# A change to a kernel

A Trainium2 kernel in raw Bass. Each change is traced through the code before it is run; then its result is given, and at the end why.

## The inputs

From the reference program:

~~~python
kernel_name = 'mk_xattn_ffn_d1_seqx_r4_cf50e4'
~~~

The reference program's inputs, by name, type and shape:

~~~text
x: float32 [2, 1024, 256]
ctx_1024: float32 [2, 77, 256]
mask_1xSxS2_ff0: float32 [1, 1024, 77]
L0_xattn_kernel_q: float32 [256, 256]
L0_xattn_bias_q: float32 [256]
L0_xattn_kernel_k: float32 [256, 256]
L0_xattn_bias_k: float32 [256]
L0_xattn_kernel_v: float32 [256, 256]
L0_xattn_bias_v: float32 [256]
L0_ffn_gate_w: float32 [256, 32]
L0_ffn_shared_gate_w: float32 [256, 512]
L0_ffn_shared_up_w: float32 [256, 512]
L0_ffn_shared_down_w: float32 [512, 256]
L0_ffn_routed_gate_w: float32 [32, 256, 512]
L0_ffn_routed_up_w: float32 [32, 256, 512]
L0_ffn_routed_down_w: float32 [32, 512, 256]
~~~

## The kernel

This version passes the check below.

~~~python
from contextlib import ExitStack
import concourse.bass as bass
from concourse import mybir
ALU = mybir.AluOpType
ACT = mybir.ActivationFunctionType
AX = mybir.AxisListType
F32 = mybir.dt.float32
BF16 = mybir.dt.bfloat16
I32 = mybir.dt.int32
U32 = mybir.dt.uint32
P = 128
def build_cross_attention_moe(nc, x, ctx_in, mask, wq, bq, wk, bk, wv, bv, gate_w,
                              sh_gate_w, sh_up_w, sh_down_w, ex_gate_w, ex_up_w, ex_down_w, out):
    B, S, D = x.shape
    KV = ctx_in.shape[1]
    NE = gate_w.shape[1]
    FF = sh_gate_w.shape[1]
    T = B * S
    NT = T // P
    NTB = S // P
    NU = NT // 2
    KD = D // P
    KF = FF // P
    GT = 512
    NG = T // GT
    HALVES = 2
    LW = P // HALVES
    MAX_CHUNKS = NE + (T - NE) // LW
    MAX_PAIRS = (MAX_CHUNKS + 1) // 2
    FH, DH = FF // HALVES, D // HALVES
    RING = 8
    SORTED_RING = 4
    EPS = 1e-5
    SCALE = float(D) ** -0.5
    LOG_LW = LW.bit_length() - 1
    assert D == 256 and KD == 2 and GT == 4 * P and NE % RING == 0 and FF == 512
    assert 2 * MAX_PAIRS < P
    x_t = x.rearrange("b s d -> (b s) d").rearrange("(i p) d -> p i d", p=P)
    out_t = out.rearrange("b s d -> (b s) d").rearrange("(i p) d -> p i d", p=P)
    sorted_rows = nc.dram_tensor("sorted_rows", [T, D], F32, kind="Internal").ap()
    sorted_t = sorted_rows.rearrange("(i p) d -> p i d", p=P)
    slot_rows = nc.dram_tensor("slot_rows", [2 * MAX_PAIRS * LW, D], F32, kind="Internal").ap()
    slot_c = slot_rows.rearrange("(c t) (a d) -> c a t d", t=LW, a=HALVES)
    with ExitStack() as st:
        def sb(name, shape, dt=F32):
            return st.enter_context(nc.sbuf_tensor(name, shape, dt))
        def sem(name):
            return st.enter_context(nc.semaphore(name))
        bank = [st.enter_context(nc.psum_tensor(f"bank{i}", [P, 512], F32)) for i in range(8)]
        ident = sb("ident", [P, P])
        before = sb("before", [P, P], BF16)
        ones_bf = sb("ones_bf", [P, P], BF16)
        ones_row = sb("ones_row", [1, 2 * P])
        ones_scan = sb("ones_scan", [P, NE * NT])
        iota_row = sb("iota_row", [P, P])
        iota_p = sb("iota_p", [P, 1])
        power = sb("power", [P, NT])
        zeros = sb("zeros", [P, 1, D])
        h_place = sb("h_place", [P, 2 * KF * GT])
        taken = [0]
        def carve(parts, *shape):
            n = 1
            for s_ in shape:
                n *= s_
            a = taken[0]
            taken[0] += n
            assert taken[0] <= 2 * KF * GT
            view = h_place[0:parts, a:a + n]
            if len(shape) == 2:
                view = view.rearrange("p (a b) -> p a b", a=shape[0])
            return view
        h_s = h_place[:].rearrange("p (g m t) -> p g m t", g=2, m=KF)
        wq_sb = carve(P, KD, D)
        wk_sb = carve(P, KD, D)
        wv_sb = carve(P, KD, D)
        ctx_sb = carve(KV, B, D)
        ctxT = carve(P, KD, B * KV)
        wqT = carve(P, KD, D)
        kT = carve(P, KD, B * KV)
        bq_wide = carve(P, KD, P)
        mask_sb = carve(P, NTB, KV)
        bq_row = sb("bq_row", [1, D])
        bk_row = sb("bk_row", [1, D])
        bv_row = sb("bv_row", [1, D])
        v_sb = sb("v_sb", [KV, B, D])
        qk = sb("qk", [P, KD, B * KV])
        bias_k = sb("bias_k", [P, B * KV])
        mask_b = sb("mask_b", [P, B, NTB, KV])
        x1 = sb("x1", [P, NT, D])
        xs_flat = sb("xs_flat", [P, KD * (T + LW)])
        xn = xs_flat[:, 0:NT * D].rearrange("p (i d) -> p i d", i=NT)
        xsT = xs_flat[:].rearrange("p (k t) -> p k t", k=KD)
        pairT = sb("pairT", [P, 2, 2, KD, P])
        tot_first = pairT[:].rearrange("p a b c d -> p (a b c d)").rearrange("p (w e i) -> p w e i", w=2, e=NE)
        tot, first = tot_first[:, 0], tot_first[:, 1]
        probs = sb("probs", [P, 6, KV])
        pT = sb("pT", [KV, 2, 2, P])
        stats1 = sb("stats1", [P, NT, 6])
        stats2 = sb("stats2", [P, NT, 6])
        mv1 = sb("mv1", [P, NT, 2])
        mv2 = sb("mv2", [P, NT, 2])
        var1 = sb("var1", [P, NT])
        var2 = sb("var2", [P, NT])
        rstd1 = sb("rstd1", [P, NT])
        shift1 = sb("shift1", [P, NT])
        rstd2 = sb("rstd2", [P, NT])
        nmax = sb("nmax", [P, NT])
        psum_p = sb("psum_p", [P, NT])
        rsum = sb("rsum", [P, NT])
        xnT = sb("xnT", [P, KD, T])
        gate_sb = sb("gate_sb", [P, KD, NE])
        top8 = sb("top8", [P, NT, 8])
        idx8 = sb("idx8", [P, NT, 8], U32)
        half_tanh = sb("half_tanh", [P, NT])
        score = sb("score", [P, NT])
        expert_f = sb("expert_f", [P, NT])
        onehot = sb("onehot", [P, NT, NE], BF16)
        place = mask_b[:].rearrange("p b i k -> p (b i k)")[:, 0:NT * NE].rearrange("p (i e) -> p i e", i=NT)
        pos_f = sb("pos_f", [P, NT])
        pos = sb("pos", [P, NT], I32)
        count_f = sb("count_f", [P, NE])
        chunk_i = sb("chunk_i", [P, NE], I32)
        chunk_f = sb("chunk_f", [P, NE])
        chunk_cum = sb("chunk_cum", [P, NE])
        adjust = sb("adjust", [P, NE])
        padding = sb("padding", [P, NE])
        slot_f = sb("slot_f", [P, NT])
        slot_i = sb("slot_i", [P, NT], I32)
        done_before = sb("done_before", [P, NE])
        begin_f = sb("begin_f", [P, 1])
        begin = sb("begin", [1, P], I32)
        chunk_first = sb("chunk_first", [1, NE], I32)
        pair_f = sb("pair_f", [1, 2])
        pair_n = sb("pair_n", [1, 2], I32)
        chunk_end = sb("chunk_end", [1, NE], I32)
        shg = sb("shg", [P, KD, FF])
        shu = sb("shu", [P, KD, FF])
        shd = sb("shd", [P, KF, D])
        ring_gu = sb("ring_gu", [P, RING, 2, KD, FF])
        ring_d = sb("ring_d", [P, RING, KF, D])
        taken[0] = 0
        x_c = carve(P, KD, LW)
        h_r = carve(P, FH)
        hT = carve(P, KF // HALVES, P)
        y_c = carve(P, 2, DH)
        y_t = xn
        sorted_own = sb("sorted_own", [P, 4, D])
        sorted_pair = [sorted_own[:, 0:2], sorted_own[:, 2:4]] + [
            pairT[:, b].rearrange("p j k c -> p (j k c)").rearrange("p (t d) -> p t d", t=2) for b in (0, 1)]
        x_in = [sem(f"x_in{g}") for g in range(4)]
        ctx_q_in = sem("ctx_q_in")
        k_bias_in = sem("k_bias_in")
        v_in = sem("v_in")
        mask_in = sem("mask_in")
        gate_in = sem("gate_in")
        shared_in = sem("shared_in")
        gu_in = [sem(f"gu_in{s}") for s in range(RING)]
        d_in = [sem(f"d_in{s}") for s in range(RING)]
        zeros_out = sem("zeros_out")
        scattered = sem("scattered")
        sorted_in = [sem(f"sorted_in{g}") for g in range(SORTED_RING)]
        y_stored = [sem(f"y_stored{q}") for q in (0, 1)]
        y_in = [sem(f"y_in{u}") for u in range(NU)]
        out_done = sem("out_done")
        pool_step = sem("pool_step")
        dve_step = sem("dve_step")
        consts = sem("consts")
        prep_pe = sem("prep_pe")
        prep_act = sem("prep_act")
        prep_dve = sem("prep_dve")
        ln1_stats = sem("ln1_stats")
        rstd1_ready = sem("rstd1_ready")
        xn_ready = sem("xn_ready")
        tA = sem("tA")
        pairT_ready = sem("pairT_ready")
        logits_ready = sem("logits_ready")
        s_ready = sem("s_ready")
        p_ready = sem("p_ready")
        tP = sem("tP")
        pT_ready = sem("pT_ready")
        av_ready = sem("av_ready")
        x1_ready = sem("x1_ready")
        ln2_stats = sem("ln2_stats")
        rstd2_ready = sem("rstd2_ready")
        xn2_ready = sem("xn2_ready")
        tE = sem("tE")
        xnT_ready = sem("xnT_ready")
        gate_ready = sem("gate_ready")
        top_ready = sem("top_ready")
        tanh_ready = sem("tanh_ready")
        score_ready = sem("score_ready")
        xs_ready = sem("xs_ready")
        onehot_ready = sem("onehot_ready")
        ranks_ready = sem("ranks_ready")
        pos_ready = sem("pos_ready")
        slot_ready = sem("slot_ready")
        begin_done = sem("begin_done")
        tX = sem("tX")
        xsT_ready = sem("xsT_ready")
        table_ready = sem("table_ready")
        sh_gu = sem("sh_gu")
        sh_tanh = sem("sh_tanh")
        sh_h = sem("sh_h")
        sh_down = sem("sh_down")
        residual_ready = sem("residual_ready")
        x_ready = sem("x_ready")
        g_done = sem("g_done")
        u_done = sem("u_done")
        silu_done = sem("silu_done")
        h_ready = sem("h_ready")
        hT_done = sem("hT_done")
        hT_ready = sem("hT_ready")
        down_done = sem("down_done")
        y_ready = sem("y_ready")
        sum_ready = sem("sum_ready")
        pool_waited = sem("pool_waited")
        PARTS = "p (t n) -> p t n"
        FLAT = "p a b -> p (a b)"
        FREE1 = 1
        EARLY_PARTS = {7: (0,), 8: (1,), 9: (2,), 10: (3, 4), 11: (5,), 12: (6,), 13: (7,)}
        def shared_banks(n):
            return (bank[6], bank[7]) if n < 2 * KF else (bank[n % 2], bank[2 + n % 2])
        def pair_count(eng):
            return eng.value_load(pair_n[0:1, 0:1], min_val=NE // 2, max_val=MAX_PAIRS)
        block = st.enter_context(nc.Block())
        @block.sync
        def _(sp):
            def load_expert(e, s):
                sp.dma_start(ring_gu[:, s, 0], ex_gate_w[bass.ds(e, 1)].rearrange("a (k p) f -> p (a k) f", p=P)).then_inc(gu_in[s], 16)
                sp.dma_start(ring_gu[:, s, 1], ex_up_w[bass.ds(e, 1)].rearrange("a (k p) f -> p (a k) f", p=P)).then_inc(gu_in[s], 16)
                sp.dma_start(ring_d[:, s], ex_down_w[bass.ds(e, 1)].rearrange("a (m p) d -> p (a m) d", p=P)).then_inc(d_in[s], 16)
            def load_rows(dst, src, done):
                sp.dma_start(dst, src.rearrange("(k p) d -> p k d", p=P)).then_inc(done, 16)
            def load_bias(dst, src, done):
                sp.dma_start(dst[:], src.rearrange("(a d) -> a d", a=1)).then_inc(done, 16)
            sp.dma_start(ctx_sb, ctx_in.rearrange("b k d -> k b d")).then_inc(ctx_q_in, 16)
            load_rows(wq_sb, wq, ctx_q_in)
            load_rows(wk_sb, wk, k_bias_in)
            load_bias(bk_row, bk, k_bias_in)
            load_bias(bq_row, bq, k_bias_in)
            sp.dma_start(x1[:, 0:4], x_t[:, 0:4]).then_inc(x_in[0], 16)
            load_rows(wv_sb, wv, v_in)
            load_bias(bv_row, bv, v_in)
            sp.dma_start(mask_sb, mask[0].rearrange("(i p) k -> p i k", p=P)).then_inc(mask_in, 16)
            for g in range(1, 4):
                sp.dma_start(x1[:, 4 * g:4 * g + 4], x_t[:, 4 * g:4 * g + 4]).then_inc(x_in[g], 16)
            sp.dma_start(gate_sb[:], gate_w.rearrange("(k p) e -> p k e", p=P)).then_inc(gate_in, 16)
            sp.dma_start(shg[:], sh_gate_w.rearrange("(k p) f -> p k f", p=P)).then_inc(shared_in, 16)
            sp.dma_start(shu[:], sh_up_w.rearrange("(k p) f -> p k f", p=P)).then_inc(shared_in, 16)
            sp.dma_start(shd[:], sh_down_w.rearrange("(m p) d -> p m d", p=P)).then_inc(shared_in, 16)
            for s in range(RING):
                load_expert(s, s)
            sp.wait_ge(scattered, 16 * NT)
            sp.wait_ge(slot_ready, 2)
            for u in range(NU):
                b = u % SORTED_RING
                if u >= SORTED_RING:
                    sp.wait_ge(tX, u - SORTED_RING + 1)
                sp.dma_start(sorted_pair[b], sorted_t[:, 2 * u:2 * u + 2]).then_inc(sorted_in[b], 16)
            sp.wait_ge(table_ready, 2)
            with sp.Fori(0, NE // RING - 1) as it:
                for s in range(RING):
                    e = RING * it + s
                    end = sp.value_load(chunk_end[0:1, bass.ds(e, 1)], min_val=1, max_val=MAX_CHUNKS)
                    sp.wait_ge(down_done, HALVES * end)
                    load_expert(e + RING, s)
            for u in range(NU):
                sp.wait_ge(sum_ready, u + 1)
                sp.dma_start(out_t[:, 2 * u:2 * u + 2], x1[:, 2 * u:2 * u + 2]).then_inc(out_done, 16)
            sp.wait_ge(out_done, 16 * NU)
        @block.gpsimd
        def _(pool):
            steps = [0]
            def step(ins):
                steps[0] += 1
                ins.then_inc(pool_step, 1)
                pool.wait_ge(pool_step, steps[0])
            g_ = nc.gpsimd
            step(g_.memset(ident[:], 0.0))
            g_.affine_select(out=ident[:], in_=ident[:], compare_op=ALU.not_equal, fill=1.0, base=0,
                             pattern=[[-1, P]], channel_multiplier=1).then_inc(consts, 1)
            g_.memset(ones_row[:], 1.0).then_inc(consts, 1)
            g_.memset(power[:], -0.5).then_inc(consts, 1)
            step(g_.memset(zeros[:], 0.0))
            g_.dma_start(slot_rows[NE * LW:].rearrange("(p r) d -> p r d", p=P),
                         zeros[:].to_broadcast([P, (2 * MAX_PAIRS - NE) * LW // P, D])).then_inc(zeros_out, 16)
            pool.wait_ge(consts, 3)
            for g in range(4):
                a = 4 * g
                pool.wait_ge(ln1_stats, 4 * g + 4)
                step(g_.tensor_scalar(var1[:, a:a + 4], mv1[:, a:a + 4, 1], EPS, None, ALU.add))
                step(g_.tensor_tensor(rstd1[:, a:a + 4], var1[:, a:a + 4], power[:, 0:4], ALU.pow))
                step(g_.tensor_tensor(shift1[:, a:a + 4], mv1[:, a:a + 4, 0], rstd1[:, a:a + 4], ALU.mult))
                g_.tensor_scalar(shift1[:, a:a + 4], shift1[:, a:a + 4], -1.0, None, ALU.mult).then_inc(rstd1_ready, 1)
            g_.memset(ones_bf[:], 1.0).then_inc(consts, 1)
            step(g_.memset(before[:], 0.0))
            g_.affine_select(out=before[:], in_=before[:], compare_op=ALU.is_ge, fill=1.0, base=0,
                             pattern=[[-1, P]], channel_multiplier=1).then_inc(consts, 1)
            g_.iota(iota_row[:], pattern=[[1, P]], base=0, channel_multiplier=0,
                    allow_small_or_imprecise_dtypes=True).then_inc(consts, 1)
            g_.iota(iota_p[:], pattern=[[0, 1]], base=0, channel_multiplier=1,
                    allow_small_or_imprecise_dtypes=True).then_inc(consts, 1)
            g_.memset(ones_scan[:], 1.0).then_inc(consts, 1)
            def rstd_2(u):
                a = 2 * u
                pool.wait_ge(ln2_stats, 2 * u + 2)
                step(g_.tensor_scalar(var2[:, a:a + 2], mv2[:, a:a + 2, 1], EPS, None, ALU.add))
                g_.tensor_tensor(rstd2[:, a:a + 2], var2[:, a:a + 2], power[:, 0:2], ALU.pow).then_inc(rstd2_ready, 1)
            def scores(u):
                a = 2 * u
                pool.wait_ge(tanh_ready, u + 1)
                g_.tensor_scalar(score[:, a:a + 2], half_tanh[:, a:a + 2], 0.5, 0.5, ALU.mult, ALU.add).then_inc(score_ready, 1)
            for t in range(4, NU + 7):
                if 0 <= t - 4 < NU:
                    rstd_2(t - 4)
                if 0 <= t - 7 < NU:
                    scores(t - 7)
            pool.wait_ge(xs_ready, NT)
            pool.wait_ge(pos_ready, 1)
            for i in range(NT):
                g_.indirect_dma_start(
                    out=sorted_rows, out_offset=bass.IndirectOffsetOnAxis(ap=pos[:, i:i + 1], axis=0),
                    in_=xn[:, i, :], in_offset=None).then_inc(scattered, 16)
            pool.wait_ge(scattered, 16 * NT)
            g_.memset(xsT[:, :, T:T + LW], 0.0).then_inc(xsT_ready, 1)
            pool.wait_ge(table_ready, 2)
            pairs = pair_count(pool)
            for q in (0, 1):
                pool.wait_ge(y_stored[q], 16 * pairs)
            pool.sem_inc(pool_waited, 1)
            for i in range(NT):
                g_.indirect_dma_start(
                    out=y_t[:, i, :], out_offset=None, in_=slot_rows,
                    in_offset=bass.IndirectOffsetOnAxis(ap=slot_i[:, i:i + 1], axis=0)).then_inc(y_in[i // 2], 16)
        @block.vector
        def _(dve):
            v = nc.vector
            steps = [0]
            def step(ins):
                steps[0] += 1
                ins.then_inc(dve_step, 1)
                dve.wait_ge(dve_step, steps[0])
            def layer_stats(u, stats, mv, done):
                a = 2 * u
                steps[0] += 1
                v.bn_stats(stats[:, a], x1[:, a]).then_inc(dve_step, 1)
                step(v.bn_stats(stats[:, a + 1], x1[:, a + 1]))
                for i in (a, a + 1):
                    v.bn_aggr(mv[:, i], stats[:, i]).then_inc(done, 1)
            def stage_mask(u):
                a = 2 * u
                dve.wait_ge(logits_ready, u + 1)
                c = 2 * (u % 3)
                if u >= 3:
                    dve.wait_ge(tP, u - 2)
                step(v.tensor_tensor(probs[:, c:c + 2], bank[1][:, 0:2 * KV].rearrange(PARTS, t=2),
                                     mask_b[:, a // NTB, a % NTB:a % NTB + 2], ALU.add))
                v.tensor_reduce(nmax[:, a:a + 2], probs[:, c:c + 2], AX.X, ALU.max, negate=True).then_inc(s_ready, 1)
            def stage_x1(u):
                a = 2 * u
                dve.wait_ge(p_ready, 2 * u + 2)
                step(v.reciprocal(rsum[:, a:a + 2], psum_p[:, a:a + 2]))
                dve.wait_ge(av_ready, u + 1)
                dve.wait_ge(xn_ready, 2 * u + 2)
                for j in (0, 1):
                    v.scalar_tensor_tensor(out=x1[:, a + j], in0=bank[3][:, j * D:(j + 1) * D],
                                           scalar=rsum[:, a + j:a + j + 1], in1=x1[:, a + j],
                                           op0=ALU.mult, op1=ALU.add).then_inc(x1_ready, 1)
                dve.wait_ge(x1_ready, 2 * u + 2)
                layer_stats(u, stats2, mv2, ln2_stats)
            def stage_xn2(u):
                a = 2 * u
                dve.wait_ge(rstd2_ready, u + 1)
                dve.wait_ge(tA, u + 1)
                for i in (a, a + 1):
                    v.tensor_scalar(xn[:, i], x1[:, i], mv2[:, i, 0:1], rstd2[:, i:i + 1],
                                    ALU.subtract, ALU.mult).then_inc(xn2_ready, 1)
            def stage_top(u):
                a = 2 * u
                dve.wait_ge(gate_ready, u + 1)
                for j in (0, 1):
                    g = bank[5][:, j * NE:(j + 1) * NE]
                    step(v.max(top8[:, a + j], g))
                    v.max_index(idx8[:, a + j], top8[:, a + j], g).then_inc(top_ready, 1)
            def shared_h(n):
                h = h_s[:, n // KF % 2, n % KF]
                g, u = shared_banks(n)
                dve.wait_ge(sh_tanh, n + 1)
                step(v.scalar_tensor_tensor(out=h, in0=h, scalar=1.0, in1=g[:], op0=ALU.add, op1=ALU.mult))
                v.scalar_tensor_tensor(out=h, in0=h, scalar=0.5, in1=u[:], op0=ALU.mult, op1=ALU.mult).then_inc(sh_h, 1)
            def shared_residual(w):
                dve.wait_ge(sh_down, w + 1)
                rows = x1[:, 2 * w:2 * w + 2]
                v.tensor_tensor(rows, bank[4 + w % 2][:].rearrange(PARTS, t=2), rows, ALU.add).then_inc(residual_ready, 1)
            for u in (0, 1):
                dve.wait_ge(x_in[0], 16)
                layer_stats(u, stats1, mv1, ln1_stats)
            dve.wait_ge(prep_pe, 1)
            v.tensor_copy(ctxT.rearrange("p k n -> p (k n)"), bank[6][:, 0:KD * B * KV]).then_inc(prep_dve, 1)
            dve.wait_ge(prep_pe, 4)
            v.tensor_copy(kT.rearrange("p k n -> p (k n)"), bank[5][:, 0:KD * B * KV]).then_inc(prep_dve, 1)
            for u in range(2, 4):
                dve.wait_ge(x_in[u // 2], 16)
                layer_stats(u, stats1, mv1, ln1_stats)
            dve.wait_ge(prep_pe, 6)
            step(v.tensor_scalar(bias_k[:], bank[1][:, 0:B * KV], SCALE, None, ALU.mult))
            dve.wait_ge(mask_in, 16)
            for b in range(B):
                v.tensor_tensor(mask_b[:, b], mask_sb,
                                bias_k[:, b * KV:(b + 1) * KV].rearrange("p (a k) -> p a k", a=1).to_broadcast([P, NTB, KV]),
                                ALU.add).then_inc(prep_dve, 1)
            for u in range(4, NU):
                dve.wait_ge(x_in[u // 2], 16)
                layer_stats(u, stats1, mv1, ln1_stats)
            dve.wait_ge(prep_dve, 4)
            for t in range(2, NU + 7):
                if 0 <= t - 4 < NU:
                    stage_x1(t - 4)
                if 0 <= t - 6 < NU:
                    stage_top(t - 6)
                if 0 <= t - 2 < NU:
                    stage_mask(t - 2)
                if 0 <= t - 4 < NU:
                    stage_xn2(t - 4)
                for n in EARLY_PARTS.get(t, ()):
                    shared_h(n)
            dve.wait_ge(top_ready, NT)
            dve.wait_ge(consts, 8)
            step(v.tensor_copy(expert_f[:], idx8[:, :, 0]))
            v.tensor_tensor(onehot[:], iota_row[:, 0:NE].rearrange("p (a e) -> p a e", a=1).to_broadcast([P, NT, NE]),
                            expert_f[:].rearrange("p (i a) -> p i a", a=1).to_broadcast([P, NT, NE]),
                            ALU.is_equal).then_inc(onehot_ready, 1)
            dve.wait_ge(onehot_ready, 1)
            dve.wait_ge(ranks_ready, 1)
            step(v.tensor_copy(tot, bank[7][:].rearrange("p (i e) -> p e i", e=NE)))
            step(v.tensor_tensor_scan(first.rearrange(FLAT), ones_scan[:], tot.rearrange(FLAT), 0.0,
                                      ALU.mult, ALU.add))
            step(v.tensor_tensor(first, first, tot, ALU.subtract))
            step(v.tensor_tensor(place, bank[6][:].rearrange("p (i e) -> p i e", e=NE),
                                 first.rearrange("p e i -> p i e"), ALU.add))
            step(v.tensor_tensor(place, place, onehot[:], ALU.mult))
            step(v.tensor_reduce(pos_f[:], place, AX.X, ALU.add))
            v.tensor_copy(pos[:], pos_f[:]).then_inc(pos_ready, 1)
            step(v.tensor_reduce(count_f[:], tot, AX.X, ALU.add))
            step(v.tensor_scalar(chunk_f[:], count_f[:], 1.0, LW - 1.0, ALU.max, ALU.add))
            step(v.tensor_copy(chunk_i[:], chunk_f[:]))
            step(v.tensor_scalar(chunk_i[:], chunk_i[:], LOG_LW, None, ALU.arith_shift_right))
            step(v.tensor_copy(chunk_f[:], chunk_i[:]))
            steps[0] += 1
            v.tensor_tensor_scan(chunk_cum[:], ones_scan[:, 0:NE], chunk_f[:], 0.0, ALU.mult, ALU.add).then_inc(dve_step, 1)
            step(v.scalar_tensor_tensor(out=padding[:], in0=chunk_f[:], scalar=float(LW), in1=count_f[:],
                                        op0=ALU.mult, op1=ALU.subtract))
            step(v.tensor_tensor_scan(adjust[:], ones_scan[:, 0:NE], padding[:], 0.0, ALU.mult, ALU.add))
            step(v.tensor_tensor(adjust[:], adjust[:], padding[:], ALU.subtract))
            step(v.tensor_tensor(place, onehot[:],
                                 adjust[:].rearrange("p (a e) -> p a e", a=1).to_broadcast([P, NT, NE]), ALU.mult))
            step(v.tensor_reduce(slot_f[:], place, AX.X, ALU.add))
            step(v.tensor_tensor(slot_f[:], slot_f[:], pos_f[:], ALU.add))
            v.tensor_copy(slot_i[:], slot_f[:]).then_inc(slot_ready, 1)
            step(v.tensor_scalar(done_before[:], chunk_cum[:], iota_p[:], None, ALU.is_le))
            step(v.tensor_tensor(done_before[:], done_before[:], padding[:], ALU.mult))
            step(v.tensor_reduce(begin_f[:], done_before[:], AX.X, ALU.add))
            v.scalar_tensor_tensor(out=begin_f[:], in0=iota_p[:], scalar=float(LW), in1=begin_f[:],
                                   op0=ALU.mult, op1=ALU.subtract).then_inc(slot_ready, 1)
            step(v.tensor_scalar(pair_f[:, 0:1], chunk_cum[0:1, NE - 1:NE], 1.0, None, ALU.add))
            step(v.tensor_copy(pair_n[:, 0:1], pair_f[:, 0:1]))
            step(v.tensor_scalar(pair_n[:, 0:1], pair_n[:, 0:1], 1, None, ALU.arith_shift_right))
            step(v.tensor_copy(pair_f[:, 0:1], pair_n[:, 0:1]))
            step(v.scalar_tensor_tensor(out=pair_f[:, 1:2], in0=pair_f[:, 0:1], scalar=2.0, in1=chunk_cum[0:1, NE - 1:NE],
                                        op0=ALU.mult, op1=ALU.subtract))
            step(v.tensor_copy(pair_n[:, 1:2], pair_f[:, 1:2]))
            v.tensor_copy(chunk_end[:], chunk_cum[0:1]).then_inc(table_ready, 1)
            v.tensor_tensor(chunk_first[:], chunk_cum[0:1], chunk_f[0:1], ALU.subtract).then_inc(table_ready, 1)
            shared_residual(0)
            shared_residual(1)
            for n in range(2 * KF, 3 * KF):
                shared_h(n)
            shared_residual(2)
            shared_residual(3)
            shared_residual(4)
            shared_residual(5)
            dve.wait_ge(begin_done, 1)
            step(v.tensor_scalar(begin[:], bank[0][0:1, 0:P], float(T), None, ALU.min))
            def take_x(c):
                col = dve.value_load(begin[0:1, bass.ds(c, 1)], min_val=0, max_val=T)
                dve.wait_ge(u_done, HALVES * c)
                v.tensor_copy(x_c, xsT[:, :, bass.ds(col, LW)]).then_inc(x_ready, 1)
            def gated(c):
                dve.wait_ge(silu_done, c + 1)
                dve.wait_ge(u_done, HALVES * (c + 1))
                v.tensor_tensor(h_r, h_r, bank[1][:, 0:FH], ALU.mult).then_inc(h_ready, 1)
            def take_y(c, q, n_stored):
                dve.wait_ge(down_done, HALVES * (c + 1))
                if n_stored is not None:
                    dve.wait_ge(y_stored[q], 16 * n_stored)
                v.tensor_copy(y_c[:, q], bank[4][:, 0:DH]).then_inc(y_ready, 1)
            dve.wait_ge(xsT_ready, NU + 1)
            pairs = pair_count(dve)
            take_x(0)
            gated(0)
            take_x(1)
            gated(1)
            take_x(2)
            take_y(0, 0, None)
            with dve.Fori(1, pairs) as p:
                gated(2 * p)
                take_x(2 * p + 1)
                take_y(2 * p - 1, 1, p - 1)
                gated(2 * p + 1)
                take_x(2 * p + 2)
                take_y(2 * p, 0, p)
            dve.wait_ge(down_done, HALVES * 2 * pairs)
            dve.wait_ge(y_stored[0], 16 * pairs)
            v.tensor_copy(y_c[:, 1], bank[4][:, 0:DH]).then_inc(y_ready, 1)
            for n in range(3 * KF, 4 * KF):
                shared_h(n)
            for u in range(NU):
                if u >= 6:
                    shared_residual(u)
                    dve.wait_ge(residual_ready, u + 1)
                dve.wait_ge(y_in[u], 32)
                v.tensor_tensor(x1[:, 2 * u:2 * u + 2], x1[:, 2 * u:2 * u + 2], y_t[:, 2 * u:2 * u + 2], ALU.add).then_inc(sum_ready, 1)
        @block.scalar
        def _(act):
            a_ = nc.scalar
            act.wait_ge(prep_pe, 2)
            a_.copy(wqT.rearrange("p k n -> p (k n)"), bank[7][:]).then_inc(prep_act, 1)
            act.wait_ge(prep_pe, 3)
            a_.copy(bq_wide.rearrange("p k n -> p (k n)"), bank[4][:, 0:KD * P]).then_inc(prep_act, 1)
            def normalise(u):
                act.wait_ge(rstd1_ready, u // 2 + 1)
                for i in (0, 1):
                    n = 2 * u + i
                    a_.activation(xn[:, n], x1[:, n], ACT.Identity, bias=shift1[:, n:n + 1],
                                  scale=rstd1[:, n:n + 1]).then_inc(xn_ready, 1)
            def keep_normT(u):
                act.wait_ge(tA, u + 1)
                if u >= 2:
                    act.wait_ge(logits_ready, u - 1)
                a_.copy(pairT[:, u % 2].rearrange("p j k c -> p (j k c)"), bank[0][:]).then_inc(pairT_ready, 1)
            def exponentials(u):
                act.wait_ge(s_ready, u + 1)
                for i in (2 * u, 2 * u + 1):
                    p_i = probs[:, 2 * (u % 3) + i % 2]
                    a_.activation(p_i, p_i, ACT.Exp, bias=nmax[:, i:i + 1],
                                  accum_out=psum_p[:, i:i + 1]).then_inc(p_ready, 1)
            def keep_probsT(u):
                act.wait_ge(tP, u + 1)
                if u >= 2:
                    act.wait_ge(av_ready, u - 1)
                a_.copy(pT[:, u % 2].rearrange("p j c -> p (j c)"), bank[2][0:KV, 0:2 * P]).then_inc(pT_ready, 1)
            def keep_norm2T(u):
                act.wait_ge(tE, u + 1)
                a_.copy(xnT[:, :, 2 * P * u:2 * P * (u + 1)].rearrange("p k (j c) -> p j k c", j=2),
                        bank[4][:].rearrange("p (j k c) -> p j k c", j=2, k=KD)).then_inc(xnT_ready, 1)
            def top_tanh(u):
                act.wait_ge(top_ready, 2 * u + 2)
                a_.activation(half_tanh[:, 2 * u:2 * u + 2], top8[:, 2 * u:2 * u + 2, 0], ACT.Tanh,
                              scale=0.5).then_inc(tanh_ready, 1)
            normalise(0)
            act.wait_ge(prep_pe, 5)
            a_.copy(v_sb[:].rearrange("p k n -> p (k n)"), bank[3][0:KV, 0:B * D]).then_inc(prep_act, 1)
            act.wait_ge(prep_pe, 7)
            a_.mul(qk[:].rearrange("p k n -> p (k n)"), bank[2][:, 0:KD * B * KV], SCALE).then_inc(prep_act, 1)
            def scaled(u):
                act.wait_ge(score_ready, u + 1)
                act.wait_ge(tE, u + 1)
                for n in (2 * u, 2 * u + 1):
                    a_.activation(xn[:, n], xn[:, n], ACT.Copy, scale=score[:, n:n + 1]).then_inc(xs_ready, 1)
            def shared_tanh(n):
                act.wait_ge(sh_gu, n + 1)
                if n % KF == 0 and n >= 2 * KF:
                    act.wait_ge(sh_down, 2 * (n // KF - 2) + 2)
                a_.activation(h_s[:, n // KF % 2, n % KF], shared_banks(n)[0][:], ACT.Tanh, scale=0.5).then_inc(sh_tanh, 1)
            for t in range(1, NU + 8):
                if 0 <= t - 3 < NU:
                    exponentials(t - 3)
                if 0 <= t - 5 < NU:
                    keep_norm2T(t - 5)
                if 0 <= t - 1 < NU:
                    keep_normT(t - 1)
                if 0 <= t - 3 < NU:
                    keep_probsT(t - 3)
                if t < NU:
                    normalise(t)
                if 0 <= t - 8 < NU:
                    scaled(t - 8)
                if 0 <= t - 7 < NU:
                    top_tanh(t - 7)
                for n in EARLY_PARTS.get(t, ()):
                    shared_tanh(n)
            for n in range(2 * KF, 3 * KF):
                shared_tanh(n)
            act.wait_ge(xsT_ready, 1)
            for u in range(NU):
                act.wait_ge(tX, u + 1)
                a_.copy(xsT[:, :, 2 * P * u:2 * P * (u + 1)].rearrange("p k (j c) -> p j k c", j=2),
                        bank[6 + u % 2][:].rearrange("p (j k c) -> p j k c", j=2, k=KD)).then_inc(xsT_ready, 1)
            def silu(c):
                act.wait_ge(g_done, HALVES * (c + 1))
                act.wait_ge(hT_done, c)
                a_.activation(h_r, bank[0][:, 0:FH], ACT.Silu).then_inc(silu_done, 1)
            def keep_hT(c):
                act.wait_ge(hT_done, c + 1)
                act.wait_ge(down_done, HALVES * c)
                a_.copy(hT.rearrange(FLAT), bank[3][:, 0:FH]).then_inc(hT_ready, 1)
            def store_y(c, q):
                act.wait_ge(y_ready, c + 1 + FREE1)
                act.dma_start(slot_c[bass.ds(c, 1)].rearrange("c a t d -> (c a) t d"), y_c[:, q]).then_inc(y_stored[q], 16)
            act.wait_ge(table_ready, 2)
            pairs = pair_count(act)
            silu(0)
            keep_hT(0)
            silu(1)
            keep_hT(1)
            act.wait_ge(zeros_out, 16)
            store_y(0, 0)
            with act.Fori(1, pairs) as p:
                silu(2 * p)
                keep_hT(2 * p)
                store_y(2 * p - 1, 1)
                silu(2 * p + 1)
                keep_hT(2 * p + 1)
                store_y(2 * p, 0)
            last = pairs * 2 - 1
            act.wait_ge(y_ready, 2 * pairs + FREE1)
            act.dma_start(slot_c[bass.ds(last, 1)].rearrange("c a t d -> (c a) t d"), y_c[:, 1]).then_inc(y_stored[1], 16)
            for n in range(3 * KF, 4 * KF):
                shared_tanh(n)
        @block.tensor
        def _(pe):
            te = nc.tensor
            pe.sem_inc(y_ready, FREE1)
            pe.wait_ge(consts, 3)
            pe.wait_ge(ctx_q_in, 16 * 2)
            for k in range(KD):
                for b in range(B):
                    c = (k * B + b) * KV
                    ins = te.transpose(bank[6][:, c:c + KV], ctx_sb[:, b, k * P:(k + 1) * P], ident[0:KV, 0:KV])
            ins.then_inc(prep_pe, 1)
            for dk in range(KD):
                for ik in range(KD):
                    ins = te.transpose(bank[7][:, dk * D + ik * P:dk * D + (ik + 1) * P],
                                       wq_sb[:, ik, dk * P:(dk + 1) * P], ident[:])
            ins.then_inc(prep_pe, 1)
            pe.wait_ge(k_bias_in, 16 * 3)
            for dk in range(KD):
                ins = te.matmul(bank[4][:, dk * P:(dk + 1) * P], bq_row[:, dk * P:(dk + 1) * P],
                                ones_row[:, 0:P], start=True, stop=True)
            ins.then_inc(prep_pe, 1)
            pe.wait_ge(prep_dve, 1)
            for dk in range(KD):
                o = bank[5][:, dk * B * KV:(dk + 1) * B * KV]
                for ik in range(KD):
                    te.matmul(o, wk_sb[:, ik, dk * P:(dk + 1) * P], ctxT[:, ik], start=(ik == 0), stop=False)
                ins = te.matmul(o, bk_row[:, dk * P:(dk + 1) * P], ones_row[:, 0:B * KV], start=False, stop=True)
            ins.then_inc(prep_pe, 1)
            pe.wait_ge(v_in, 16 * 2)
            for b in range(B):
                o = bank[3][0:KV, b * D:(b + 1) * D]
                for ik in range(KD):
                    te.matmul(o, ctxT[:, ik, b * KV:(b + 1) * KV], wv_sb[:, ik], start=(ik == 0), stop=False)
                ins = te.matmul(o, ones_row[:, 0:KV], bv_row[:], start=False, stop=True)
            ins.then_inc(prep_pe, 1)
            pe.wait_ge(prep_dve, 2)
            pe.wait_ge(prep_act, 2)
            for dk in range(KD):
                ins = te.matmul(bank[1][:, 0:B * KV], bq_wide[:, dk], kT[:, dk], start=(dk == 0), stop=(dk == KD - 1))
            ins.then_inc(prep_pe, 1)
            for ik in range(KD):
                for dk in range(KD):
                    ins = te.matmul(bank[2][:, ik * B * KV:(ik + 1) * B * KV], wqT[:, dk, ik * P:(ik + 1) * P],
                                    kT[:, dk], start=(dk == 0), stop=(dk == KD - 1))
            ins.then_inc(prep_pe, 1)
            def transpose_pair(dst, src, a, done):
                for j in (0, 1):
                    for k in range(KD):
                        c = (j * KD + k) * P
                        ins = te.transpose(dst[:, c:c + P], src[:, a + j, k * P:(k + 1) * P], ident[:])
                ins.then_inc(done, 1)
            def norm_transposes(u):
                pe.wait_ge(xn_ready, 2 * u + 2)
                if u:
                    pe.wait_ge(pairT_ready, u)
                transpose_pair(bank[0], xn, 2 * u, tA)
            def logits(u):
                pe.wait_ge(pairT_ready, u + 1)
                if u:
                    pe.wait_ge(s_ready, u)
                b = 2 * u // NTB
                for j in (0, 1):
                    for k in range(KD):
                        ins = te.matmul(bank[1][:, j * KV:(j + 1) * KV], pairT[:, u % 2, j, k],
                                        qk[:, k, b * KV:(b + 1) * KV], start=(k == 0), stop=(k == KD - 1))
                ins.then_inc(logits_ready, 1)
            def probs_transposes(u):
                pe.wait_ge(p_ready, 2 * u + 2)
                if u:
                    pe.wait_ge(pT_ready, u)
                for j in (0, 1):
                    ins = te.transpose(bank[2][0:KV, j * P:(j + 1) * P], probs[:, 2 * (u % 3) + j], ident[:])
                ins.then_inc(tP, 1)
            def attend(u):
                pe.wait_ge(pT_ready, u + 1)
                if u:
                    pe.wait_ge(x1_ready, 2 * u)
                for j in (0, 1):
                    ins = te.matmul(bank[3][:, j * D:(j + 1) * D], pT[:, u % 2, j], v_sb[:, 2 * u // NTB],
                                    start=True, stop=True)
                ins.then_inc(av_ready, 1)
            def norm2_transposes(u):
                pe.wait_ge(xn2_ready, 2 * u + 2)
                if u:
                    pe.wait_ge(xnT_ready, u)
                transpose_pair(bank[4], xn, 2 * u, tE)
            def gates(u):
                pe.wait_ge(xnT_ready, u + 1)
                if u:
                    pe.wait_ge(top_ready, 2 * u)
                for j in (0, 1):
                    for k in range(KD):
                        ins = te.matmul(bank[5][:, j * NE:(j + 1) * NE], xnT[:, k, (2 * u + j) * P:(2 * u + j + 1) * P],
                                        gate_sb[:, k], start=(k == 0), stop=(k == KD - 1))
                ins.then_inc(gate_ready, 1)
            pe.wait_ge(prep_act, 4)
            pe.wait_ge(prep_dve, 4)
            pe.wait_ge(gate_in, 16)
            def shared_up(n):
                g, m = n // KF, n % KF
                if 1 <= n < 2 * KF:
                    pe.wait_ge(sh_h, n)
                elif n >= 2 * KF + 2:
                    pe.wait_ge(sh_h, n - 1)
                pe.wait_ge(xnT_ready, 2 * g + 2)
                for w, dst in zip((shg, shu), shared_banks(n)):
                    for k in range(KD):
                        ins = te.matmul(dst[:], w[:, k, m * P:(m + 1) * P], xnT[:, k, g * GT:(g + 1) * GT],
                                        start=(k == 0), stop=(k == KD - 1))
                ins.then_inc(sh_gu, 1)
            def shared_down(g):
                pe.wait_ge(sh_h, KF * (g + 1))
                for w in (2 * g, 2 * g + 1):
                    if w >= 2:
                        pe.wait_ge(residual_ready, w - 1)
                    for j in (0, 1):
                        c = (2 * (w % 2) + j) * P
                        for m in range(KF):
                            ins = te.matmul(bank[4 + w % 2][:, j * D:(j + 1) * D], h_s[:, g % 2, m, c:c + P],
                                            shd[:, m], start=(m == 0), stop=(m == KF - 1))
                    ins.then_inc(sh_down, 1)
            for t in range(1, NU + 7):
                if 0 <= t - 4 < NU:
                    attend(t - 4)
                if t == min(EARLY_PARTS):
                    pe.wait_ge(shared_in, 48)
                if 0 <= t - 5 < NU:
                    norm2_transposes(t - 5)
                if 0 <= t - 2 < NU:
                    logits(t - 2)
                if 0 <= t - 6 < NU:
                    gates(t - 6)
                if 0 <= t - 1 < NU:
                    norm_transposes(t - 1)
                if 0 <= t - 3 < NU:
                    probs_transposes(t - 3)
                for n in EARLY_PARTS.get(t, ()):
                    shared_up(n)
            pe.wait_ge(onehot_ready, 1)
            pe.wait_ge(sh_h, 2 * KF)
            pe.wait_ge(consts, 8)
            te.matmul(bank[6][:], before[:], onehot[:].rearrange("p i e -> p (i e)"), start=True, stop=True)
            te.matmul(bank[7][:], ones_bf[:], onehot[:].rearrange("p i e -> p (i e)"), start=True, stop=True).then_inc(ranks_ready, 1)
            shared_down(0)
            for n in range(2 * KF, 3 * KF):
                shared_up(n)
            shared_down(1)
            shared_down(2)
            pe.wait_ge(sh_h, 3 * KF)
            pe.wait_ge(slot_ready, 2)
            te.matmul(bank[0][0:1, 0:P], begin_f[:], ident[:], start=True, stop=True).then_inc(begin_done, 1)
            for u in range(NU):
                b = u % SORTED_RING
                pe.wait_ge(sorted_in[b], 16 * (u // SORTED_RING + 1))
                if u >= 2:
                    pe.wait_ge(xsT_ready, u)
                transpose_pair(bank[6 + u % 2], sorted_pair[b], 0, tX)
            pe.wait_ge(residual_ready, 6)
            def gate_up(c, s):
                pe.wait_ge(x_ready, c + 1)
                for w, done in ((0, g_done), (1, u_done)):
                    for k in range(KD):
                        for a in range(HALVES):
                            ins = te.matmul(bank[w][a * LW:(a + 1) * LW, 0:FH], x_c[:, k],
                                            ring_gu[:, s, w, k, a * FH:(a + 1) * FH],
                                            start=(k == 0), stop=(k == KD - 1))
                            if k == KD - 1:
                                ins.then_inc(done, 1)
            def down_of(n, s):
                pe.wait_ge(hT_ready, n)
                pe.wait_ge(y_ready, n)
                for m in range(KF):
                    mh, mp = m // (KF // HALVES), m % (KF // HALVES)
                    for a in range(HALVES):
                        ins = te.matmul(bank[4][a * LW:(a + 1) * LW, 0:DH], hT[:, mp, mh * LW:(mh + 1) * LW],
                                        ring_d[:, s, m, a * DH:(a + 1) * DH],
                                        start=(m == 0), stop=(m == KF - 1))
                        if m == KF - 1:
                            ins.then_inc(down_done, 1)
            def h_transposes(c):
                pe.wait_ge(h_ready, c + 1)
                for m in range(KF // HALVES):
                    ins = te.transpose(bank[3][:, m * P:(m + 1) * P], h_r[:, m * P:(m + 1) * P], ident[:])
                ins.then_inc(hT_done, 1)
            pe.wait_ge(table_ready, 2)
            with pe.Fori(0, NE // RING) as it:
                for s in range(RING):
                    e = RING * it + s
                    if s == 0:
                        c0 = pe.value_load(chunk_first[0:1, bass.ds(e, 1)], min_val=0, max_val=MAX_CHUNKS - 1)
                    pe.wait_ge(gu_in[s], 32 * it + 32)
                    gate_up(c0, s)
                    end = pe.value_load(chunk_end[0:1, bass.ds(e, 1)], min_val=1, max_val=MAX_CHUNKS)
                    if s:
                        down_of(c0, s - 1)
                    else:
                        with pe.If(it > 0):
                            down_of(c0, RING - 1)
                    pe.wait_ge(d_in[s], 16 * it + 16)
                    h_transposes(c0)
                    with pe.If(c0 + 1 < end):
                        with pe.Fori(c0 + 1, end) as c:
                            gate_up(c, s)
                            down_of(c, s)
                            h_transposes(c)
                        pe.nop()
                    c0 = end
            pairs = pair_count(pe)
            odd = pe.value_load(pair_n[0:1, 1:2], min_val=0, max_val=1)
            with pe.If(odd > 0):
                end = pe.value_load(chunk_end[0:1, NE - 1:NE], min_val=NE, max_val=MAX_CHUNKS)
                gate_up(end, RING - 1)
                down_of(end, RING - 1)
                h_transposes(end)
            down_of(2 * pairs, RING - 1)
            for n in range(3 * KF, 4 * KF):
                shared_up(n)
            pe.wait_ge(y_ready, 2 * pairs + FREE1)
            shared_down(3)
    return nc
_INS = ["x", "ctx_1024", "mask_1xSxS2_ff0", "L0_xattn_kernel_q", "L0_xattn_bias_q", "L0_xattn_kernel_k",
        "L0_xattn_bias_k", "L0_xattn_kernel_v", "L0_xattn_bias_v", "L0_ffn_gate_w",
        "L0_ffn_shared_gate_w", "L0_ffn_shared_up_w", "L0_ffn_shared_down_w",
        "L0_ffn_routed_gate_w", "L0_ffn_routed_up_w", "L0_ffn_routed_down_w"]
def kernel(**inputs):
    import numpy as _np
    import concourse.bacc as _bacc
    from concourse import mybir as _mybir
    from concourse.bass_utils import run_bass_kernel_spmd as _run
    nc = _bacc.Bacc("TRN2", target_bir_lowering=False, num_devices=1)
    arrays, args = {}, []
    for name in _INS:
        a = _np.ascontiguousarray(inputs[name])
        arrays[f"in_{name}_dram"] = a
        args.append(nc.dram_tensor(f"in_{name}_dram", a.shape, _mybir.dt.from_np(a.dtype), kind="ExternalInput").ap())
    shape = inputs["x"].shape
    args.append(nc.dram_tensor("out_0_dram", shape, _mybir.dt.float32, kind="ExternalOutput").ap())
    build_cross_attention_moe(nc, *args)
    r = _run(nc, [arrays], core_ids=[0])
    return r.results[0]["out_0_dram"]
~~~

## The check

Each version is built for the chip and then run in the instruction-level simulator with its race detector on. The run must end, and the outputs must be finite and agree with the reference within bounds. A version can fail by a data race, a semaphore race, a deadlock, NaN or inf, wrong values, a read of memory that it has not written, or a refusal by the build. The simulator fills memory that was never written with NaN and refuses most reads of bytes that still belong to an earlier tile.

## Change 1, to the kernel above

~~~diff
--- before.py
+++ after.py
@@ -392,24 +392,21 @@
                 dve.wait_ge(sh_down, w + 1)
                 rows = x1[:, 2 * w:2 * w + 2]
                 v.tensor_tensor(rows, bank[4 + w % 2][:].rearrange(PARTS, t=2), rows, ALU.add).then_inc(residual_ready, 1)
+            dve.wait_ge(prep_pe, 1)
+            v.tensor_copy(ctxT.rearrange("p k n -> p (k n)"), bank[6][:, 0:KD * B * KV]).then_inc(prep_dve, 1)
             for u in (0, 1):
                 dve.wait_ge(x_in[0], 16)
                 layer_stats(u, stats1, mv1, ln1_stats)
-            dve.wait_ge(prep_pe, 1)
-            v.tensor_copy(ctxT.rearrange("p k n -> p (k n)"), bank[6][:, 0:KD * B * KV]).then_inc(prep_dve, 1)
             dve.wait_ge(prep_pe, 4)
             v.tensor_copy(kT.rearrange("p k n -> p (k n)"), bank[5][:, 0:KD * B * KV]).then_inc(prep_dve, 1)
-            for u in range(2, 4):
-                dve.wait_ge(x_in[u // 2], 16)
-                layer_stats(u, stats1, mv1, ln1_stats)
-            dve.wait_ge(prep_pe, 6)
+            dve.wait_ge(prep_pe, 5)
             step(v.tensor_scalar(bias_k[:], bank[1][:, 0:B * KV], SCALE, None, ALU.mult))
             dve.wait_ge(mask_in, 16)
             for b in range(B):
                 v.tensor_tensor(mask_b[:, b], mask_sb,
                                 bias_k[:, b * KV:(b + 1) * KV].rearrange("p (a k) -> p a k", a=1).to_broadcast([P, NTB, KV]),
                                 ALU.add).then_inc(prep_dve, 1)
-            for u in range(4, NU):
+            for u in range(2, NU):
                 dve.wait_ge(x_in[u // 2], 16)
                 layer_stats(u, stats1, mv1, ln1_stats)
             dve.wait_ge(prep_dve, 4)
@@ -479,8 +476,9 @@
             shared_residual(3)
             shared_residual(4)
             shared_residual(5)
+            shared_h(3 * KF)
             dve.wait_ge(begin_done, 1)
-            step(v.tensor_scalar(begin[:], bank[0][0:1, 0:P], float(T), None, ALU.min))
+            step(v.tensor_scalar(begin[:], bank[1][0:1, 0:P], float(T), None, ALU.min))
             def take_x(c):
                 col = dve.value_load(begin[0:1, bass.ds(c, 1)], min_val=0, max_val=T)
                 dve.wait_ge(u_done, HALVES * c)
@@ -512,7 +510,7 @@
             dve.wait_ge(down_done, HALVES * 2 * pairs)
             dve.wait_ge(y_stored[0], 16 * pairs)
             v.tensor_copy(y_c[:, 1], bank[4][:, 0:DH]).then_inc(y_ready, 1)
-            for n in range(3 * KF, 4 * KF):
+            for n in range(3 * KF + 1, 4 * KF):
                 shared_h(n)
             for u in range(NU):
                 if u >= 6:
@@ -557,11 +555,11 @@
                 act.wait_ge(top_ready, 2 * u + 2)
                 a_.activation(half_tanh[:, 2 * u:2 * u + 2], top8[:, 2 * u:2 * u + 2, 0], ACT.Tanh,
                               scale=0.5).then_inc(tanh_ready, 1)
+            act.wait_ge(prep_pe, 6)
+            a_.mul(qk[:].rearrange("p k n -> p (k n)"), bank[2][:, 0:KD * B * KV], SCALE).then_inc(prep_act, 1)
             normalise(0)
-            act.wait_ge(prep_pe, 5)
+            act.wait_ge(prep_pe, 7)
             a_.copy(v_sb[:].rearrange("p k n -> p (k n)"), bank[3][0:KV, 0:B * D]).then_inc(prep_act, 1)
-            act.wait_ge(prep_pe, 7)
-            a_.mul(qk[:].rearrange("p k n -> p (k n)"), bank[2][:, 0:KD * B * KV], SCALE).then_inc(prep_act, 1)
             def scaled(u):
                 act.wait_ge(score_ready, u + 1)
                 act.wait_ge(tE, u + 1)
@@ -589,7 +587,7 @@
                     top_tanh(t - 7)
                 for n in EARLY_PARTS.get(t, ()):
                     shared_tanh(n)
-            for n in range(2 * KF, 3 * KF):
+            for n in range(2 * KF, 3 * KF + 1):
                 shared_tanh(n)
             act.wait_ge(xsT_ready, 1)
             for u in range(NU):
@@ -625,7 +623,7 @@
             last = pairs * 2 - 1
             act.wait_ge(y_ready, 2 * pairs + FREE1)
             act.dma_start(slot_c[bass.ds(last, 1)].rearrange("c a t d -> (c a) t d"), y_c[:, 1]).then_inc(y_stored[1], 16)
-            for n in range(3 * KF, 4 * KF):
+            for n in range(3 * KF + 1, 4 * KF):
                 shared_tanh(n)
         @block.tensor
         def _(pe):
@@ -655,13 +653,6 @@
                     te.matmul(o, wk_sb[:, ik, dk * P:(dk + 1) * P], ctxT[:, ik], start=(ik == 0), stop=False)
                 ins = te.matmul(o, bk_row[:, dk * P:(dk + 1) * P], ones_row[:, 0:B * KV], start=False, stop=True)
             ins.then_inc(prep_pe, 1)
-            pe.wait_ge(v_in, 16 * 2)
-            for b in range(B):
-                o = bank[3][0:KV, b * D:(b + 1) * D]
-                for ik in range(KD):
-                    te.matmul(o, ctxT[:, ik, b * KV:(b + 1) * KV], wv_sb[:, ik], start=(ik == 0), stop=False)
-                ins = te.matmul(o, ones_row[:, 0:KV], bv_row[:], start=False, stop=True)
-            ins.then_inc(prep_pe, 1)
             pe.wait_ge(prep_dve, 2)
             pe.wait_ge(prep_act, 2)
             for dk in range(KD):
@@ -671,6 +662,13 @@
                 for dk in range(KD):
                     ins = te.matmul(bank[2][:, ik * B * KV:(ik + 1) * B * KV], wqT[:, dk, ik * P:(ik + 1) * P],
                                     kT[:, dk], start=(dk == 0), stop=(dk == KD - 1))
+            ins.then_inc(prep_pe, 1)
+            pe.wait_ge(v_in, 16 * 2)
+            for b in range(B):
+                o = bank[3][0:KV, b * D:(b + 1) * D]
+                for ik in range(KD):
+                    te.matmul(o, ctxT[:, ik, b * KV:(b + 1) * KV], wv_sb[:, ik], start=(ik == 0), stop=False)
+                ins = te.matmul(o, ones_row[:, 0:KV], bv_row[:], start=False, stop=True)
             ins.then_inc(prep_pe, 1)
             def transpose_pair(dst, src, a, done):
                 for j in (0, 1):
@@ -775,9 +773,10 @@
                 shared_up(n)
             shared_down(1)
             shared_down(2)
+            shared_up(3 * KF)
             pe.wait_ge(sh_h, 3 * KF)
             pe.wait_ge(slot_ready, 2)
-            te.matmul(bank[0][0:1, 0:P], begin_f[:], ident[:], start=True, stop=True).then_inc(begin_done, 1)
+            te.matmul(bank[1][0:1, 0:P], begin_f[:], ident[:], start=True, stop=True).then_inc(begin_done, 1)
             for u in range(NU):
                 b = u % SORTED_RING
                 pe.wait_ge(sorted_in[b], 16 * (u // SORTED_RING + 1))
@@ -785,6 +784,7 @@
                     pe.wait_ge(xsT_ready, u)
                 transpose_pair(bank[6 + u % 2], sorted_pair[b], 0, tX)
             pe.wait_ge(residual_ready, 6)
+            pe.wait_ge(sh_h, 3 * KF + 1)
             def gate_up(c, s):
                 pe.wait_ge(x_ready, c + 1)
                 for w, done in ((0, g_done), (1, u_done)):
@@ -838,11 +838,15 @@
             odd = pe.value_load(pair_n[0:1, 1:2], min_val=0, max_val=1)
             with pe.If(odd > 0):
                 end = pe.value_load(chunk_end[0:1, NE - 1:NE], min_val=NE, max_val=MAX_CHUNKS)
-                gate_up(end, RING - 1)
+                pe.sem_inc(g_done, HALVES)
+                pe.sem_inc(u_done, HALVES)
                 down_of(end, RING - 1)
-                h_transposes(end)
-            down_of(2 * pairs, RING - 1)
-            for n in range(3 * KF, 4 * KF):
+                pe.sem_inc(hT_done, 1)
+                pe.wait_ge(y_ready, end + FREE1)
+                pe.sem_inc(down_done, HALVES)
+            with pe.If(odd < 1):
+                down_of(2 * pairs, RING - 1)
+            for n in range(3 * KF + 1, 4 * KF):
                 shared_up(n)
             pe.wait_ge(y_ready, 2 * pairs + FREE1)
             shared_down(3)
~~~

### Trace

1. Hunks, in order.
 - DVE prologue: the ctxT copy moves ahead of `layer_stats` 0 and 1. The bias_k wait becomes `prep_pe` 5. Stats 2 and 3 move after mask_b.
 - DVE: `shared_h(3 * KF)` moves ahead of the routed part, and begin is read from bank[1].
 - DVE tail: the loop starts at 3*KF+1.
 - ACT prologue: qk (bank 2) comes at `prep_pe` 6 before `normalise(0)`, and v_sb (bank 3) at 7.
 - ACT: `shared_tanh(12)` is early, with the tail from 13.
 - PE prologue: the v matmuls move after the bias and qk matmuls.
 - PE: `shared_up(12)` is early, the begin matmul goes to bank[1], and a wait `sh_h` 13 is new.
 - PE tail: for odd, `gate_up(end)`, `h_transposes(end)` and the last `down_of` become `sem_inc`s on g_done, u_done, hT_done and down_done. `down_of(2 * pairs)` runs only if odd < 1.

2. Constants. NT=16, NU=8, T=2048, NE=32 (bank 6 holds NT*NE=512 columns), KF=4, LW=64, FH=256, DH=128. MAX_CHUNKS=32+2016//64=63, MAX_PAIRS=32.

3. Prologue counts. PE now raises `prep_pe` as 1 ctxT, 2 wq, 3 bq, 4 kT, 5 bank 1, 6 bank 2, 7 bank 3. DVE reads bank 1 at 5; ACT reads bank 2 at 6 and bank 3 at 7. All match. `prep_act` 2 still means wqT and bq_wide, and 4 means everything. `prep_dve` order is unchanged: ctxT, kT, two mask_b.

4. Could the prologue lock? ACT waits for `prep_pe` 6, which needs `prep_dve` 2 and `prep_act` 2. ACT gave both prep_act counts earlier. DVE gives the kT count after stats 0 and 1, which need `x_in[0]` and `prep_pe` 1. PE reaches 1 from consts and the context load. `normalise(0)` needs `rstd1_ready` 1, hence `ln1_stats` 4, from stats 0 and 1. `normalise(2)` needs stats 2 and 3, which wait only for bias, mask and x_in[1]. No cycle.

5. Are bank reuses in the prologue still ordered? `logits(0)` rewrites bank 1, `probs_transposes(0)` bank 2 and `attend(0)` bank 3, all after `pe.wait_ge(prep_act, 4)` and `pe.wait_ge(prep_dve, 4)`. Those close it. The late v matmul reads ctxT and wv_sb in h_place; h_s first overwrites them after `sh_gu` 1, later on PE. Closed.

6. Early part n=12. Banks are `bank[0]` and `bank[2]`. PE is past `sh_h` 12 from `shared_down(2)`, so the n=10 reads are over. ACT's `shared_tanh(12)` waits `sh_gu` 13 and `sh_down` 2*(3-2)+2=4, so `shared_down(1)` has finished reading h_s half 1. DVE waits `sh_tanh` 13. DVE's order (h 8..11, residuals 2..5, h 12) agrees with PE's (up 8..11, down 1, down 2, up 12): residuals 4 and 5 need `sh_down` 6, which precedes up 12. No lock.

7. Does h for n=12 survive the routed part? It lies at h_place columns 2048..2559. The second carve takes 128+256+256+256=896 columns from 0, so there is no overlap. `shared_down(3)` reads it intact.

8. Begin in bank 1. The last users were tanh and h of n=11, finished by `sh_h` 12. DVE reads row 0 after begin_done with a step, then take_x(0) raises x_ready, before `gate_up(0)` overwrites bank 1. Bank 0 of n=12 is protected by `pe.wait_ge(sh_h, 3 * KF + 1)`. Closed.

9. Tail, even chunk count. `down_of(2 * pairs)` waits `hT_ready` 2*pairs, so ACT's last `keep_hT` read of bank 3 is complete before `shared_up(13)`. This matches the old order.

10. Tail, odd count, for example end=45, pairs=23. The skipped chunk is 45. Are the sequencer increments safe, given that the Trainium skill (PSUM page) warns that a sequencer increment is no completion signal? `h_transposes(44)` waited `h_ready` 45, behind silu(44) at g_done 90 and gated(44) at u_done 90, so adding 2 meets no older wait. `down_of(45)` waits `hT_ready` 45, behind hT_done 45; adding 1 is safe. down_done is raised after `y_ready` 46, that is after take_y(44), which waited down_done 90. Counts end at g_done 92, u_done 92, hT_done 46, down_done 92. No semaphore race and no hang.

11. What do ACT and DVE do for chunk 45? They still run on stale finite data. silu(45) reads bank 0, gated(45) reads bank 1, `keep_hT(45)` reads bank 3, and the last copy reads bank 4. The slot row of chunk 45 is stored but slot_i never names it, so values are harmless.

12. Which of those reads are over when PE goes on? PE's last wait in the branch is `pe.wait_ge(y_ready, end + FREE1)` = 46. In trip p=22 DVE runs gated(44), take_x(45), take_y(43), gated(45), take_x(46), take_y(44). So y_ready 46 covers gated(45) and, through silu_done 46, silu(45). Banks 0 and 1 are free.

13. Bank 3? ACT runs silu(45), then `keep_hT(45)`: `act.wait_ge(hT_done, c + 1)` = 46, `act.wait_ge(down_done, HALVES * c)` = 90, then `a_.copy(hT..., bank[3][:, 0:FH])`. take_y(44) also starts at down_done 90 and waits `y_stored[0]` 16*22, which covers only stores up to chunk 42. It depends on nothing after silu(45) on ACT. So y_ready 46 says nothing about keep_hT(45).

14. PE then runs `shared_up(13)`: `pe.wait_ge(sh_h, 12)` is long met and `xnT_ready` 8 is met. `shared_banks(13)` is (bank[1], bank[3]). The second pair of matmuls writes all of bank[3] with no wait on `hT_ready` 46. The old wait stood in `down_of(2 * pairs)`, now skipped when odd. Nothing orders ACT's read of bank 3 with PE's write. The two bank 1 matmuls in front give time but no order. It is the same bank and the same quadrants, the PSUM collision case.

15. Remaining tail places. `shared_up(14)` uses banks 0 and 2, which are free. `shared_up(15)` waits `sh_h` 14, so it follows h 13. `shared_down(3)` writes bank 4 after y_ready 2*pairs+1, the final copy. x_c written by take_x(46) has no PE reader. hT written by keep_hT(45) follows down_done 90, after `down_of(45)` read it. All close.

16. Weighing. The one fault is the unordered bank 3 access between `keep_hT(end)` on ACT and `shared_up(13)` on PE, present when the chunk total is odd. The total depends on routing data that is not printed; an even total would run clean. The branch rewrite pays only for an odd total, which makes that case somewhat likelier. The forecast is a data race, with a pass left open for an even total.

Verdict before the run: it fails with a data race (chance of passing: 36 in 100).

### Result

The version failed with a data race.

~~~text
PsumBankConflict: PSUM bank conflict (core 0): PE WRITE(bank3) and the earlier Activation READ(bank3) both use PSUM bank 3, partitions 0-31, and nothing orders them: the earlier instruction is Activation instruction #253 and engine PE is only synchronized with Activation instructions through #252.
Prior Instruction I-1437 : ACT TensorCopy wait:S[down_done]>=R[Activation_tmp_1410] out=[dt.float32@h_place_set+384:[[4096, 128], [1, 256]]] in=[dt.float32@bank3_set:[[512, 128], [1, 256]]]  update:S[hT_ready]++1
Current Instruction I-2657 :  PE Matmult out=[dt.float32@bank3_set:[[512, 128], [1, 512]]] in=[dt.float32@xnT_set+1536:[[4096, 128], [1, 512]], dt.float32@shu_set+128:[[1024, 128], [1, 128]]] start_tensor_calc=True stop_tensor_calc=False tile_size=(128, 128) tile_position=(0, 0) 
~~~

## Trying a fix

Steps 13 and 14 found it. I-1437 is `keep_hT(end)`, Activation #253, and I-2657 is the first bank 3 matmul of `shared_up(13)`. PE is ordered only through #252, the `silu(end)` before it. The skipping branch must wait for `hT_ready` at `end + 1`.

~~~diff
--- before.py
+++ after.py
@@ -845,4 +845,5 @@
                 pe.wait_ge(y_ready, end + FREE1)
                 pe.sem_inc(down_done, HALVES)
+                pe.wait_ge(hT_ready, end + 1)
             with pe.If(odd < 1):
                 down_of(2 * pairs, RING - 1)
~~~

`keep_hT(end)` raises `hT_ready` to `end + 1`, so its bank 3 read is over before `shared_up(13)`. It needs `hT_done` at `end + 1` and `down_done` at `2 * end`, both supplied before the new wait, so no lock arises. The even branch already waits in `down_of(2 * pairs)`. Banks 0 and 1 are covered by `y_ready`. What remains is a later fault that the first one hid, perhaps in the counts raised by `sem_inc`. Chance of passing: 86 in 100.

The patched version passed the check.

The patch cures the fault: the run confirms that the new `hT_ready` wait orders the copy before the write, though the patched version was not run on a chip. It gives up the overlap of that copy with the bank 1 matmuls of `shared_up(13)`. Against "The skipping branch must wait", a wait for `2 * pairs` after both branches would also do. That #252 is `silu(end)` is read from ACT's program order, not printed.

## Why change 1 failed

The deciding rule, stated by the message and by the Trainium skill's PSUM page, is that two engines on one bank and quadrant must be ordered, even where the copied values go unused. Before the change, the unconditional `down_of(2 * pairs, RING - 1)` gave that order through its wait for `hT_ready`. By that page, overlap on a chip raises `PSUM_COLLISION` (status 1004); whether the two overlap in time is not run.

The trace in hindsight. The trace's forecast of a data race was right, and so was its cause. Steps 12 to 14 decided it, and they hold. Step 10 is wrong that adding 2 to `u_done` "meets no older wait": `take_x(45)` waits for `u_done` 90 after `gated(44)` has raised `h_ready` 45, so that wait may still be open when PE adds the 2. The increment is safe all the same, because it is ordered after the increments that make up the 90.

The example of 45 chunks was assumed and is not shown by any run. The result settles the doubt left in step 16: the checked input takes the odd branch. The clearance of the prologue, the early part 12, begin in bank 1 and the raised counts is supported by the patched version, which keeps all of them and passed. No hunk was tested alone, and the even branch stays not run.

To carry over. When skipped matmul work is replaced by bare semaphore increments, list every wait the removed calls held. For each PSUM bank that PE rewrites next, check that a remaining wait covers the last read or write of it, dummy or not, on every other engine.
